# A change to a kernel

A Trainium2 kernel in Tile for eight cores. Each change is traced through the code before it is run; then its result is given, and at the end why.

## The inputs

From the reference program:

~~~python
kernel_name = 'mk_cond_resid_d1_seqx_r4_a0b8fd'
_drawn_inputs = setup_float32
def setup_float32(seed: int=0):
    np.random.seed(seed)
    _w = jnp.asarray
    def _rec_inputs():
        import jax
        import jax.numpy as jnp
        _rk = jax.random.key(0)
        x = -0.000125 + 0.9999 * jax.random.normal(jax.random.fold_in(_rk, 1), (32, 256, 256), jnp.float32)
        _lenS = 256 - jax.random.randint(jax.random.fold_in(_rk, 7), (32,), 0, max(1, 256 // 4) + 1, jnp.int32)
        _lenS2 = 256 - jax.random.randint(jax.random.fold_in(_rk, 8), (32,), 0, max(1, 256 // 4) + 1, jnp.int32)
        cond_1024 = -0.00493535 + 1.00056 * jax.random.normal(jax.random.fold_in(_rk, 11), (32, 256), jnp.float32)
        return (x, cond_1024)
    x, cond_1024 = _rec_inputs()
    def _L0_cond_setup():
        import jax, jax.numpy as jnp
        import numpy as np
        import math
        N, T, D, H = (64, 128, 256, 256)
        key = jax.random.key(0)
        k1, k2, k3, k4 = jax.random.split(key, 4)
        x = jax.random.normal(k1, (N, T, D), dtype=jnp.float32)
        h0 = jax.random.normal(k2, (N, H), dtype=jnp.float32)
        Wx = jax.random.normal(k3, (D, 4 * H), dtype=jnp.float32) / math.sqrt(D)
        Wh = jax.random.normal(k4, (H, 4 * H), dtype=jnp.float32) / math.sqrt(H)
        b = jnp.zeros((4 * H,), dtype=jnp.float32)
        return {'x': x, 'h0': h0, 'Wx': Wx, 'Wh': Wh, 'b': b}
    _L0_cond_all = _L0_cond_setup()
    _L0_cond_in = {k: v for k, v in _L0_cond_all.items() if k in ('Wx', 'Wh', 'b')}
    del _L0_cond_all
    return {'x': x, 'cond_1024': cond_1024, 'L0_cond_Wx': _L0_cond_in['Wx'], 'L0_cond_Wh': _L0_cond_in['Wh'], 'L0_cond_b': _L0_cond_in['b']}
def setup_float32(seed=0):
    import zlib
    import numpy as np
    out = dict(_drawn_inputs(seed))
    spreads = {'L0_cond_b': (0.0, 0.1)}
    factors = {'cond_1024': 4.679}
    for name, (base, spread) in spreads.items():
        noise = np.random.default_rng([zlib.crc32(name.encode()), seed]).standard_normal(out[name].shape)
        drawn = base * np.exp(spread * noise) if base else spread * noise
        out[name] = jnp.asarray(drawn.astype(out[name].dtype))
    for name, factor in factors.items():
        out[name] = (out[name] * factor).astype(out[name].dtype)
    return out
def setup_inputs():
    return {k: jnp.asarray(v).astype(jnp.bfloat16) for k, v in setup_float32(0).items()}
~~~

## The kernel

This version passes the check below.

~~~python
from concourse import mybir
import concourse.bass as bass
from concourse.masks import make_identity
BF = mybir.dt.bfloat16
F32 = mybir.dt.float32
ACT = mybir.ActivationFunctionType
ALU = mybir.AluOpType
ENG = mybir.EngineType
S, L, W = 16, 16, 24
K = W + L
R = 4
NP = L // 2
M = 2
KA, KB = W - 1 - M, K - 1 - M
TOLC, TOLH = 2.0 ** -8, 2.0 ** -6
DIRECT = 2
def input_shard_spec():
    return {
        "x": (("core_a", "core_b", "hbm"), None, None),
        "cond_1024": (("core_a", "core_b", "hbm"), None),
    }
def jof(kk):
    return (kk - W) % L
def sof(kk):
    return max(0, -((kk - W) // L))
CH = {"i": 0, "f": 2, "o": 4, "g": 6}
def kernel(tc, ins, outs):
    nc = tc.nc
    x, cond = ins["x"], ins["cond_1024"]
    wx_d, wh_d, b_d = ins["L0_cond_Wx"], ins["L0_cond_Wh"], ins["L0_cond_b"]
    out = outs[0]
    mm = nc.tensor.matmul
    act = nc.scalar.activation
    tt = nc.vector.tensor_tensor
    with (
        tc.sbuf_pool(name="const", bufs=1) as const,
        tc.sbuf_pool(name="work", bufs=2) as work,
        tc.psum_pool(name="psum", bufs=1) as psum,
    ):
        xsb = const.tile([128, 8, 256], BF, name="xsb")
        wx = const.tile([128, 2, 1024], BF, name="wx")
        wh = const.tile([128, 2, 1024], BF, name="wh")
        bia = const.tile([128, 128], BF, name="bia")
        nc.vector.memset(bia[:], 0.0)
        h0 = const.tile([R, 256], BF, name="h0")
        xo = const.tile([128, NP, 256], BF, name="xo")
        xin = x[:, :, :].flatten().rearrange("(p j d) -> p j d", p=128, j=8)
        nc.sync.dma_start(out=xsb[:, 0:3], in_=xin[:, 0:3])
        nc.sync.dma_start(out=bia[0:8], in_=b_d[:].rearrange("(m p) -> m p", p=128))
        nc.sync.dma_start(out=wx[:], in_=wx_d[:, :].rearrange("(k p) g -> p k g", p=128))
        nc.sync.dma_start(out=h0[:], in_=cond[:, :])
        nc.sync.dma_start(out=wh[:], in_=wh_d[:, :].rearrange("(k p) g -> p k g", p=128))
        nc.sync.dma_start(out=xsb[:, 3:8], in_=xin[:, 3:8])
        xv = x[:, :, :].flatten().rearrange("(q n t d) -> t q n d", q=R * S, t=2, d=256)
        for par in range(2):
            nc.sync.dma_start(out=xo[64 * par:64 * par + 64], in_=xv[par])
        zz = const.tile([128, 384], BF, name="zz")
        nc.vector.memset(zz[:], 0.0)
        warm = const.tile([128, 1], F32, name="warm")
        act(warm[:], zz[:, 0:1], ACT.Sigmoid)
        idt = const.tile([128, 128], BF, name="idt")
        make_identity(nc, idt[:])
        sel = const.tile([128, 8, 64], BF, name="sel")
        nc.gpsimd.memset(sel[:], 0.0)
        nc.gpsimd.affine_select(
            out=sel[:], in_=sel[:], compare_op=ALU.not_equal, fill=1.0, base=0,
            pattern=[[-1, 8], [0, 64]], channel_multiplier=1,
        )
        hB = [const.tile([128, 2, 2, 2, S], BF, name=f"h{u}") for u in range(2)]
        cA = const.tile([128, 2, 2, 2, S], F32, name="cA")
        cc = [cA[:, g] for g in range(2)]
        hS = const.tile([128, 2, 2, 2, S], BF, name="hS")
        cS = const.tile([128, 2, 2, 2, S], F32, name="cS")
        h0T = const.tile([128, 2, R], BF, name="h0T")
        one = const.tile([128, 1], BF, name="one")
        good = const.tile([128, 1], BF, name="good")
        goods = const.tile([128, 8, 1], BF, name="goods")
        flag = const.tile([1, 1], mybir.dt.int32, name="flag")
        xT = const.tile([128, 8, 2, 2, R, S], BF, name="xT")
        xw = [const.tile([128, 8, R, S], BF, name=f"xw{j}") for j in range(L)]
        bbc = const.tile([128, 8, R * S], F32, name="bbc")
        osb = [const.tile([128, 256], BF, name=f"osb{p}") for p in range(NP)]
        every = [const.tile([128, 8, 256], BF, name=f"every{p}") for p in range(NP)]
        nc.vector.memset(cA[:], 0.0)
        nc.vector.memset(one[:], 1.0)
        for u in range(2):
            nc.vector.memset(hB[u][:], 0.0)
        bank = {n: psum.tile([128, 512], F32, name=f"b{n}") for n in ("f0", "f1", "i", "g", "o")}
        pb = [psum.tile([128, 512], F32, name=f"bp{b}") for b in range(2)]
        ob = psum.tile([128, 512], F32, name="bout")
        def gv(g, n):
            b, off = (bank[f"f{g}"], 0) if n == "f" else (bank[n], 64 * g)
            return b[:, off:off + 64].rearrange("p (m r s) -> p m r s", m=2, r=2)
        px = [b[:, 0:256].rearrange("p (m q) -> p m q", m=4) for b in pb]
        def prep_mm(kk, b):
            j = jof(kk)
            for m in range(4 * b, 4 * b + 4):
                for k in range(2):
                    mm(px[b][:, m % 4, :], wx[:, k, m * 128:(m + 1) * 128], xT[:, j % 8, k, j // 8].rearrange("p r s -> p (r s)"), start=(k == 0), stop=(k == 1))
        def prep_ev(kk, b):
            dst = xw[jof(kk)][:, 4 * b:4 * b + 4].rearrange("p m r s -> p m (r s)")
            bb = bbc[:, 4 * b:4 * b + 4]
            if b == 0:
                t = work.tile([128, 4, R * S], F32, name="pe0")
                nc.scalar.copy(t[:], px[0])
                nc.gpsimd.tensor_tensor(out=dst, in0=t[:], in1=bb, op=ALU.add)
            else:
                tt(out=dst, in0=px[1], in1=bb, op=ALU.add)
        def transp(jp, pt):
            for k in range(2):
                mm(pt[:, k * 128:(k + 1) * 128], xsb[:, jp, k * 128:(k + 1) * 128], idt[:], start=True, stop=True)
        def transp_ev(jp, pt, eng):
            src = pt.rearrange("p (k q h) -> p k h q", k=2, h=2)
            dst = xT[:, jp].rearrange("p k h r s -> p k h (r s)")
            if eng == "v":
                nc.vector.tensor_copy(dst, src)
            else:
                nc.scalar.copy(dst, src)
        def dummy(n, dst):
            mm(dst[:, 0:n], zz[:, 0:128], zz[:, 0:n], start=True, stop=True)
        def inj(g, kk, names):
            if kk >= K:
                return
            sg = sof(kk)
            j = jof(kk)
            for n in names:
                c = CH[n]
                dst = gv(g, n)[:, :, :, sg:S]
                if kk < DIRECT:
                    mm(dst, bia[:], sel[:, c:c + 2, 0:2 * (S - sg)], start=True, stop=False)
                    for m in range(2):
                        for k in range(2):
                            mm(gv(g, n)[:, m, :, sg:S], wx[:, k, (c + m) * 128:(c + m + 1) * 128], xT[:, j % 8, k, j // 8, 2 * g:2 * g + 2, 0:S - sg], start=False, stop=(kk == 0 and m == 1 and k == 1))
                else:
                    mm(dst, idt[:], xw[j][:, c:c + 2, 2 * g:2 * g + 2, 0:S - sg], start=True, stop=False)
        def hmm(g, kk, n):
            if kk == 0:
                return
            a = slice(sof(kk), S)
            for m in range(2):
                for k in range(2):
                    c0 = (CH[n] + m) * 128
                    mm(gv(g, n)[:, m, :, a], wh[:, k, c0:c0 + 128], hB[(kk - 1) % 2][:, k, g, :, a], start=False, stop=(k == 1 and m == 1))
        tmp = [dict(), dict()]
        def gate(g, kk, n):
            a = slice(sof(kk), S)
            t = tmp[g][n] = work.tile([128, 2, 2, S], BF if n == "o" else F32, name=f"s{n}{g}")
            act(t[:, :, :, a], gv(g, n)[:, :, :, a], ACT.Tanh if n == "g" else ACT.Sigmoid)
        def tanhc(g, kk):
            a = slice(sof(kk), S)
            t = tmp[g]["t"] = work.tile([128, 2, 2, S], BF, name=f"th{g}")
            act(t[:, :, :, a], cc[g][:, :, :, a], ACT.Tanh)
        def fc(g, kk):
            a = slice(sof(kk), S)
            t = tmp[g]["fc"] = work.tile([128, 2, 2, S], F32, name=f"fc{g}")
            tt(out=t[:, :, :, a], in0=tmp[g]["f"][:, :, :, a], in1=cc[g][:, :, :, a], op=ALU.mult)
        def ig(g, kk):
            a = slice(sof(kk), S)
            t = tmp[g]["ig"] = work.tile([128, 2, 2, S], F32, name=f"ig{g}")
            tt(out=t[:, :, :, a], in0=tmp[g]["i"][:, :, :, a], in1=tmp[g]["g"][:, :, :, a], op=ALU.mult)
        def cadd(g, kk):
            a = slice(sof(kk), S)
            tt(out=cc[g][:, :, :, a], in0=tmp[g]["fc"][:, :, :, a], in1=tmp[g]["ig"][:, :, :, a], op=ALU.add)
        def hout(g, kk):
            a = slice(sof(kk), S)
            tt(out=hB[kk % 2][:, :, g, :, a], in0=tmp[g]["o"][:, :, :, a], in1=tmp[g]["t"][:, :, :, a], op=ALU.mult)
        def out_x(kk):
            q = 64 * (jof(kk) % 2)
            mm(ob[q:q + 64, 0:256], idt[:, q:q + 64], xo[:, jof(kk) // 2], start=True, stop=False, tile_position=(0, q))
        def out_mm(kk):
            q = 64 * (jof(kk) % 2)
            for k in range(2):
                mm(ob[q:q + 64, k * 128:(k + 1) * 128], hB[kk % 2][:, k].rearrange("p g r s -> p (g r s)"), idt[:], start=False, stop=(k == 1), tile_position=(0, q))
        def out_ev(kk):
            p = jof(kk) // 2
            nc.scalar.copy(osb[p][:], ob[:, 0:256])
        AX = mybir.AxisListType
        def check():
            oks = []
            for n, a, b, tol in (("c", cA, cS, TOLC), ("h", hB[KB % 2], hS, TOLH)):
                d = work.tile([128, 8, S - 1], F32, name=f"d{n}")
                m = work.tile([128, 2], F32, name=f"m{n}")
                ok = work.tile([128, 1], F32, name=f"ok{n}")
                av, bv = a[:].rearrange("p a b r s -> p (a b r) s"), b[:].rearrange("p a b r s -> p (a b r) s")
                tt(out=d[:], in0=av[:, :, 0:S - 1], in1=bv[:, :, 1:S], op=ALU.subtract)
                nc.vector.tensor_reduce(out=m[:, 0:1], in_=d[:], op=ALU.max, axis=AX.XY, apply_absolute_value=True)
                nc.vector.tensor_reduce(out=m[:, 1:2], in_=av[:, :, 0:S - 1], op=ALU.max, axis=AX.XY, apply_absolute_value=True)
                nc.vector.scalar_tensor_tensor(out=ok[:], in0=m[:, 1:2], scalar=tol, in1=m[:, 0:1], op0=ALU.mult, op1=ALU.is_ge)
                oks.append(ok)
            tt(out=good[:], in0=oks[0][:], in1=oks[1][:], op=ALU.mult)
        with (
            tc.collective(replica_groups=[list(range(8))], shared_outs=[e[:] for e in every] + [goods[:]], sems=NP + 1) as col,
            tc.manual_schedule(engines={ENG.PE, ENG.Activation, ENG.DVE}),
        ):
            ov = out[:, :, :].flatten().rearrange("(R q j d) -> j q R d", R=8, q=R * S, j=L)
            def send(kk, col=col):
                p = jof(kk) // 2
                n = col.remote_dma_broadcast_einops(every[p][:], osb[p][:], remote_sem=col.sems[p], repeat="R p f -> S p R f")
                col.wait_inc(col.sems[p], n, acquire=[every[p][:]])
                for par in range(2):
                    nc.sync.dma_start(out=ov[2 * p + par], in_=every[p][64 * par:64 * par + 64])
            for i in range(20):
                dummy(128, bank["f0"])
            for jp, e in enumerate("vaa"):
                transp(jp, bank["iog"[jp]][:, 0:256])
                transp_ev(jp, bank["iog"[jp]][:, 0:256], e)
            for b in range(2):
                mm(px[b], bia[:], sel[:, 4 * b:4 * b + 4], start=True, stop=True)
            hp = ob[:, 0:2 * R].rearrange("p (k r) -> p k r", k=2)
            for k in range(2):
                mm(hp[:, k], h0[:, k * 128:(k + 1) * 128], idt[:R, :R], start=True, stop=True)
            for b in range(2):
                nc.vector.tensor_copy(bbc[:, 4 * b:4 * b + 4], px[b])
            nc.vector.tensor_copy(h0T[:], hp)
            for s in range((W - 1) // L + 1):
                for u in range(2):
                    nc.gpsimd.tensor_copy(hB[u][:, :, :, :, s], h0T[:].rearrange("p k (g r) -> p k g r", g=2))
            for i in range(4):
                dummy(128, bank["f0"])
            def gates(g, kk):
                for n in "fig":
                    inj(g, kk, n)
                    hmm(g, kk, n)
                    gate(g, kk, n)
                inj(g, kk, "o")
                hmm(g, kk, "o")
            for kk in range(K):
                pk = kk + 2 if DIRECT <= kk + 2 < L + DIRECT else None
                ek = kk + 1 if DIRECT <= kk + 1 < L + DIRECT else None
                ok = kk - 1 if kk - 1 >= W else None
                tj = kk + 3 if kk + 3 < 8 else None
                gates(0, kk)
                if kk > 0:
                    if ek is not None and ek > DIRECT:
                        prep_ev(ek, 1)
                    if kk - 1 != KB:
                        hout(1, kk - 1)
                fc(0, kk)
                ig(0, kk)
                cadd(0, kk)
                gate(0, kk, "o")
                if tj is not None:
                    transp(tj, ob[:, 0:256])
                    transp_ev(tj, ob[:, 0:256], "a")
                gates(1, kk)
                if ok is not None:
                    out_x(ok)
                    out_mm(ok)
                elif pk is None:
                    dummy(384, ob)
                fc(1, kk)
                ig(1, kk)
                tanhc(0, kk)
                hout(0, kk)
                gate(1, kk, "o")
                if pk is not None:
                    prep_mm(pk, 0)
                    prep_ev(pk, 0)
                    prep_mm(pk, 1)
                if pk == DIRECT:
                    prep_ev(pk, 1)
                cadd(1, kk)
                if ok is not None and jof(ok) % 2 == 1:
                    out_ev(ok)
                    send(ok)
                tanhc(1, kk)
                if kk == KA + 1:
                    nc.gpsimd.tensor_copy(hS[:], hB[KA % 2][:])
                if kk == KA:
                    nc.gpsimd.tensor_copy(cS[:], cA[:])
                if kk == KB:
                    hout(1, kk)
                    check()
                    n = col.remote_dma_broadcast_einops(goods[:], good[:], remote_sem=col.sems[NP], repeat="R p f -> S p R f")
                    col.wait_inc(col.sems[NP], n, acquire=[goods[:]])
            hout(1, K - 1)
            out_x(K - 1)
            out_mm(K - 1)
            out_ev(K - 1)
            send(K - 1)
            mm(pb[0][0:1, 0:8], one[:], goods[:].rearrange("p R f -> p (R f)"), start=True, stop=True)
            with nc.allow_low_precision("a count up to 1024"):
                nc.vector.tensor_reduce(out=flag[:], in_=pb[0][0:1, 0:8], op=ALU.add, axis=AX.X)
        ngood = nc.values_load(flag[0:1, 0:1], min_val=0, max_val=1024, skip_runtime_bounds_check_because="sum of 1024 zeros and ones")
        with tc.If(ngood < 1024):
            hE, cE = hB[(K - 1) % 2], cA
            with tc.For_i(0, S):
                hN = work.tile([128, 2, 2, 2, S], BF, name="hN")
                cN = work.tile([128, 2, 2, 2, S], F32, name="cN")
                nc.vector.tensor_copy(hN[:], hE[:])
                nc.vector.tensor_copy(cN[:], cE[:])
                nc.vector.tensor_copy(hE[:, :, :, :, 0], h0T[:].rearrange("p k (g r) -> p k g r", g=2))
                nc.vector.memset(cE[:, :, :, :, 0], 0.0)
                for a in range(2):
                    nc.vector.tensor_copy(hE[:, a, :, :, 1:S], hN[:, a, :, :, 0:S - 1])
                    nc.vector.tensor_copy(cE[:, a, :, :, 1:S], cN[:, a, :, :, 0:S - 1])
                for kk in range(W, K):
                    for g in range(2):
                        for n in "figo":
                            inj(g, kk, n)
                            hmm(g, kk, n)
                            gate(g, kk, n)
                        fc(g, kk)
                        ig(g, kk)
                        cadd(g, kk)
                        tanhc(g, kk)
                        hout(g, kk)
                    out_x(kk)
                    out_mm(kk)
                    if jof(kk) % 2 == 1:
                        out_ev(kk)
            with tc.collective(replica_groups=[list(range(8))], shared_outs=[e[:] for e in every], sems=NP) as col:
                for kk in range(W + 1, K, 2):
                    send(kk, col)
~~~

## The check

Each version is built for the chip and then run in the instruction-level simulator with its race detector on. The run must end, and the outputs must be finite and agree with the reference within bounds. A version can fail by a data race, a semaphore race, a deadlock, NaN or inf, wrong values, a read of memory that it has not written, or a refusal by the build. The simulator fills memory that was never written with NaN and refuses most reads of bytes that still belong to an earlier tile. Tile gives a tile its slot at its first write; tiles of one tag take their slots in the order in which the code first writes them, while other ready work may be reordered; a deadlock over slots is found when the kernel is built. The race detector takes semaphore waits and drains, with what follows from them, as order. Queue order serves between TensorE's matmuls and transposes, except in the row-tile case below; on another engine it does not order a compute instruction's write after an earlier compute instruction's read, whatever the distance. It also counts as data races, when nothing orders them, two engines on one PSUM bank and 32-partition quadrant, reads included; two matmuls from different row tiles of one tiling mode into one bank and quadrant; and two Pool instructions in which different Q7 cores both read or both write the same 16 partitions, the cores being counted from each operand's start partition. A wait on an engine's compute instruction covers its earlier compute instructions. Most reads of SBUF or PSUM bytes last written under another tensor's name are refused, padding included.

## Change 1, to the kernel above

~~~diff
--- before.py
+++ after.py
@@ -6,7 +6,7 @@
 ACT = mybir.ActivationFunctionType
 ALU = mybir.AluOpType
 ENG = mybir.EngineType
-S, L, W = 16, 16, 24
+S, L, W = 16, 16, 8
 K = W + L
 R = 4
 NP = L // 2
~~~

### Trace

1. The single hunk changes `W` from 24 to 8. Derived: `K` 40→24, `KA` 21→5, `KB` 37→21, plus `jof`, `sof`, the h0 seeding count, the bounds for `ok`, and the fallback's `range(W, K)`. No tile shape, pool tag, bank or semaphore count contains `W` or `K`.

2. Indices. `jof(0)` = -8 % 16 = 8, as (-24) % 16 = 8 was. `jof(7)`=15, `jof(8)`=0, `jof(23)`=15. `sof(kk)` is 1 for kk 0..7 and 0 from 8 on. Segment s≥1 at kk=0 reads block s-1, j=8, eight steps before its own start. Segment 0 starts at kk=8, j=0, so its alignment is right.

3. Is the start state right? `range((W - 1) // L + 1)` is range(1), so only segment 0 gets h0 in both `hB`. It is untouched until kk=8, because `hout` writes `a = slice(1, 16)`. At kk=8 `hmm` reads `hB[1]`, which holds h0 at s=0, and `cA` is 0 there. The other segments start from the zero memset. This is exact for segment 0 and approximate for the rest.

4. Shapes at kk=0: `gv(...)[:, :, :, 1:16]` holds 2·2·15 = 60 columns; `sel[:, c:c+2, 0:30]` holds 60; the `wx` matmuls put 2×15 against `xT[..., 0:15]`. They agree, and 30 ≤ 64.

5. Is every `xT` and `xw` slice written before use? jp 0..2 are transposed up front, and tj=3..7 at kk 0..4. `prep_mm(kk+2)` at kk=0 needs j=10, so `xT[:,2]`, already written. At kk=5 it needs j=15, slot 7, written at kk=4. `pk` runs 2..17, covering all sixteen j. kk=18 reads `xw[10]`, prepared for kk=2; kk=23 reads `xw[15]`. All are filled.

6. New overlap: `ok` begins at kk=9 while `pk` lasts through kk=15. `out_x` and `out_mm` use `ob`; `prep_mm` uses `pb`. The `ob` transposes end at kk=4, and `dummy(384, ob)` never runs, since `pk` is set for kk≤15 and `ok` for kk≥9. At kk=10, `out_ev(9)` reads `ob` after rows 0-63 (kk=9) and 64-127 were filled. The next `out_x(10)` comes in kk=11, after it in code order, so Tile's dependency orders them and no cycle forms.

7. Pool copies: `cS` at kk=5 and `hS` at kk=6 now sit among `prep_ev` adds. `hB[1]` at kk=6 holds both groups of step 5, because `hout(1, 5)` comes earlier in kk=6; its rewrite is at kk=7 and depends on the copy. All Pool operands start at partition 0, so cores do not cross partitions.

8. Does the check still compare equal times? KB=21 is j=13 of segment s; KA=5 is j=13 of segment s for segment s+1. Both parities are 1. The indices match.

9. But segment s+1 has had only six steps from zero at KA. A forget gate of about one half leaves 2^-6 of the cell's error, more where the gate is wider open; `TOLC` is 2^-8 of the maximum. The flag will very likely drop below 1024. Are wrong values then left? `with tc.If(ngood < 1024)` reruns. `goods` is broadcast to all cores, so all eight take the same branch.

10. Fallback: `hE = hB[23 % 2]` = `hB[1]`; kk=8 reads `hB[(8-1)%2]` = `hB[1]`. Each trip shifts the end states by one segment and reseeds segment 0; after 16 trips all are exact. kk 8..23 never takes the `DIRECT` branch, and every `xw` is filled. `range(9, 24, 2)` gives p = 0..7, all eight outputs. The last trip's `osb` holds exact outputs.

11. Does the second broadcast race the first? It rewrites `every[p]` and the same DRAM rows. The fallback has its own `tc.collective` with its `shared_outs`, `wait_inc` acquires `every[p]`, and the store DMAs write through `ov` of the same `out`, which Tile tracks. How the collective signals readiness lies outside the printed lines. Runtime grows by 256 recurrent steps, finite.

12. Forecast: the index algebra survives, since W=8 is congruent to 24 mod 16 and even. The riskiest new access is the fallback's resend into `every`, closed by its separate collective and Tile's tracking. Shorter warm-up error is caught by `check()` and repaired. A pass is expected, with residual risk in the seldom-run branch.

Verdict before the run: it passes the check (chance of passing: 73 in 100).

### Result

The version passed the check.

## Why change 1 passed

A near version read memory that it had not written, or went out of bounds:

~~~text
concourse.bass_interp.WorkerFailure: Worker process crashed during simulation: 1 (exit code 1), 2 (exit code 1), 3 (exit code 1), 4 (exit code 1), 5 (exit code 1), 6 (exit code 1), 7 (exit code 1), 8 (exit code 1)
Worker 1 raised RuntimeError: Attempt to read data for sbuf tensor xT_142 (id: 26) accessed memory that's uninitialized
(The other workers' errors are in this exception's `raised`, and on stderr.)
~~~

From that version to this one:

~~~diff
--- before.py
+++ after.py
@@ -7,5 +7,5 @@
 ALU = mybir.AluOpType
 ENG = mybir.EngineType
-S, L, W = 16, 16, 6
+S, L, W = 16, 16, 8
 K = W + L
 R = 4
~~~

The tight place is the rolling fill of `xT`. Before the loop only slots 0 to 2 are transposed; after that, trip kk fills slot kk+3 (`tj`), while `prep_mm(kk+2)` in the same trip reads slot `j % 8`.

With `W` = 8, j = (kk+2-8) % 16, so the slot is (kk+2) % 8. Trip 0 reads slot 2, filled up front. Trip 1 reads slot 3, filled in trip 0. Trip 5 reads slot 7, filled in trip 4. The two `DIRECT` trips read slots 0 and 1. The passing `W` = 24 gives the same slots, because 8 and 24 are both multiples of 8.

With `W` = 6 the slot becomes (kk+4) % 8. Trip 0 has `pk` = 2, so j = 12 and `prep_mm` reads slot 4, which `transp_ev` fills only in trip 1. Only `prep_mm` and the direct injections of `inj` read `xT`, so that is the read behind "sbuf tensor xT_142 ... uninitialized"; the message names the tensor, not the instruction. The direct injections at kk 0 and 1 read slots 2 and 3, both filled in time.

The rule comes from the code's own fill order; the message confirms that an unfilled slot is refused.

The shorter warm-up is guarded by `check()` and the fallback. Whether that branch was taken is not shown.

On a chip. No chip run of this version is shown, and a pass in the simulator leaves that open.

The trace in hindsight. The forecast was right. Step 5 decided it: slot 2 up front for j = 10, and slot 7 written at kk=4 before kk=5 reads it, both recounted as correct. Step 12 credits congruence mod 16 and evenness and calls the resend into `every` riskiest, whereas the near version broke on the `xT` fill that step 5 had closed. Step 9's estimate that the flag drops is a guess on the gate size, and step 11 rests on collective signalling that is not printed. The pass settles that the outputs stay within bounds at `W` = 8; it does not show whether the fallback ran.

To carry over. When a constant that shifts a modular index changes in a kernel whose tiles are filled a few trips ahead, recompute for the first trips which slot each trip reads and which trip fills it; here the fill order fits `W` = 8 and fails at `W` = 6.
